# A change to a kernel

A Trainium2 kernel in raw Bass. Each change is traced through the code before it is run; then its result is given, and at the end why.

## The inputs

From the reference program:

~~~python
kernel_name = 'mk_conv_attn_hybrid_d2_conv_nchw128_r2_aab419'
~~~

The reference program's inputs, by name, type and shape:

~~~text
x: float32 [4, 64, 32, 32]
L0_conv_W_in_f: float32 [64, 256]
L0_conv_conv_w_f: float32 [128, 2]
L0_conv_conv_b_f: float32 [128]
L0_conv_W_x_f: float32 [128, 40]
L0_conv_W_dt_f: float32 [8, 128]
L0_conv_b_dt_f: float32 [128]
L0_conv_A_log_f: float32 [128, 16]
L0_conv_D_f: float32 [128]
L0_conv_W_out_f: float32 [128, 64]
L0_conv_W_in_b: float32 [64, 256]
L0_conv_conv_w_b: float32 [128, 2]
L0_conv_conv_b_b: float32 [128]
L0_conv_W_x_b: float32 [128, 40]
L0_conv_W_dt_b: float32 [8, 128]
L0_conv_b_dt_b: float32 [128]
L0_conv_A_log_b: float32 [128, 16]
L0_conv_D_b: float32 [128]
L0_conv_W_out_b: float32 [128, 64]
L0_conv_gn_gamma: float32 [64]
L0_conv_gn_beta: float32 [64]
L1_attn_Wq: float32 [64, 64]
L1_attn_Wk: float32 [64, 64]
L1_attn_Wv: float32 [64, 64]
L1_ffn_sigma: float32 [16]
L1_ffn_phi: float32 [2048, 16]
L1_ffn_M_u: float32 [4, 3, 64, 64]
L1_ffn_M_phi_plus: float32 [4, 16, 64, 64]
L1_ffn_M_phi_minus: float32 [4, 16, 64, 64]
L1_ffn_log_weights: float32 [4]
L1_ffn_gumbel: float32 [4]
~~~

## The kernel

This version passes the check below. Parts that the changes do not touch are left out, as marked.

~~~python
from contextlib import ExitStack
import concourse.bass as bass
from concourse import mybir
F32 = mybir.dt.float32
BF16 = mybir.dt.bfloat16
F32R = mybir.dt.float32r
ALU = mybir.AluOpType
ACT = mybir.ActivationFunctionType
AX = mybir.AxisListType
B = 4
C = 64
L = 1024
H = 512
D = 128
N = 16
R = 8
GROUP = 16
GN_EPS = 1e-5
LN_EPS = 1e-5
DIRS = "fb"
# ... lines 21 to 25 left out
SPAN = 2 * 128
# ... lines 27 to 37 left out
DT_ROW = PARTS * BC
BC_ROW = DT_ROW - BC
BC_DEEP = 4
POOL_STATES = (2, 5, 9, 15)
SHARE = len(POOL_STATES)
SHARE_AHEAD = 3
def at_least(engine, semaphore, count):
    if isinstance(count, int) and count <= 0:
        return
    engine.wait_ge(semaphore, count)
class Shared:
    pass
def attention_tensors(nc, ctx):
    def sb(name, shape, dt=F32):
        return ctx.enter_context(nc.sbuf_tensor(name, shape, dt))
    a = Shared()
    a.ident = sb("ident", [128, 128])
# ... lines 55 to 62 left out
    a.minus_half = sb("minus_half", [128, TILES])
    a.qk = sb("qk", [128, 4, L], F32R)
    a.q_parts, a.k_high, a.q_row, a.k_one = (a.qk[:, j, :] for j in range(4))
    a.k_low = sb("k_low", [128, L], F32R)
    a.v_one = sb("v_one", [128, TILES, C + 1])
    names = "zeros consts weights_in idents"
    a.zeros, a.consts, a.weights_in, a.idents = [ctx.enter_context(nc.semaphore(f"a_{name}")) for name in names.split()]
    return a
def norm_tensors(nc, ctx):
    def sb(name, shape, dt=F32):
        return ctx.enter_context(nc.sbuf_tensor(name, shape, dt))
# ... lines 74 to 124 stand in the diff
                         bias=g.gn[:, 5:6]).then_inc(g.act_ready, 1)
TOKEN_NORM = 5
def center_tokens(nc, dve, semaphore, count, v, cen, sq, small, lo=0, hi=TILES):
    v, cen, sq, small = v[:, lo:hi, :], cen[:, lo:hi, :], sq[:, lo:hi, :], small[:, :, lo:hi]
    def chain(step, instruction):
        instruction.then_inc(semaphore, 1)
        dve.wait_ge(semaphore, count + step)
    chain(1, nc.vector.tensor_reduce(small[:, 0, :], v, AX.X, ALU.add))
    chain(2, nc.vector.scalar_tensor_tensor(out=cen, in0=small[:, 0, :].unsqueeze(2).to_broadcast([128, hi - lo, C]),
                                            scalar=-1.0 / C, in1=v, op0=ALU.mult, op1=ALU.add))
    chain(3, nc.vector.tensor_tensor(sq, cen, cen, ALU.mult))
    chain(4, nc.vector.tensor_reduce(small[:, 1, :], sq, AX.X, ALU.add))
    nc.vector.tensor_scalar(small[:, 1, :], small[:, 1, :], 1.0 / C, LN_EPS, ALU.mult, ALU.add).then_inc(semaphore, 1)
def mamba_stage(nc, ins, a, g, e, x1):
    with ExitStack() as ctx:
        def sb(name, shape, dt=F32):
            return ctx.enter_context(nc.sbuf_tensor(name, shape, dt))
        def sem(name):
            return ctx.enter_context(nc.semaphore(name))
        x_pair = sb("x_pair", [2 * C, B, L + 1])
        x_flat = x_pair.rearrange("c b t -> c (b t)")
        packed_in = [sb(f"packed_in_{d}", [2 * C, 3, D]) for d in DIRS]
        w_in, taps, w_gate = ([p[:, j, :] for p in packed_in] for j in range(3))
# ... lines 148 to 152 left out
        cols = [p[:, DT_ROW + R + C + N:] for p in packed_inner]
        w_dt = [sb(f"w_dt_{d}", [128, D]) for d in DIRS]
        a_neg = [sb(f"a_neg_{d}", [D, N]) for d in DIRS]
        ident = a.ident
        xc = [sb(f"xc_{d}", [D, L]) for d in DIRS]
        gate = [sb(f"gate_{d}", [D, L]) for d in DIRS]
# ... lines 159 to 162 left out
        z_raw = sb("z_raw", [D, L])
        soft = sb("soft", [D, L])
        rectified = sb("rectified", [D, L])
        minus_ident = sb("minus_ident", [128, 128])
        skip = [sb(f"skip_{d}", [D, D]) for d in DIRS]
        one_plus = sb("one_plus", [D, L])
# ... lines 169 to 175 left out
        mixed = g.mixed
        xn_t = z_raw[0:C, :]
        cen, sq = (soft[:, j * H:(j + 1) * H].rearrange("p (i c) -> p i c", c=C) for j in range(2))
        xn = one_plus[:, 0:H].rearrange("p (i c) -> p i c", c=C)
        ps_x = ctx.enter_context(nc.psum_tensor("ps_x", [128, L], F32))
        ps_d = ctx.enter_context(nc.psum_tensor("ps_d", [128, L], F32))
        ps_y = ctx.enter_context(nc.psum_tensor("ps_y", [128, L], F32))
        ps_w = ctx.enter_context(nc.psum_tensor("ps_w", [128, L], F32))
        names = """weights_in x_in z_taken consts w_conv_ready a_ready bc_out
# ... lines 185 to 197 stand in the diff
         ) = [sem(name) for name in names.split()]
        first_in = [sem(f"first_in_{d}") for d in DIRS]
        b_in = [sem(f"b_in_{i}") for i in range(BC_DEEP)]
        c_in = [sem(f"c_in_{i}") for i in range(BC_DEEP)]
# ... lines 202 to 208 stand in the diff
            return LAST_SHARE if last else POOL_STATES
        def driven_before(u, s, last=False):
            return (N - SHARE) * u + s - sum(p < s for p in shared(last))
        def shared_before(u, s, last=False):
            return SHARE * u + sum(p < s for p in shared(last))
        def halves(t):
            return [t[:, h * H:(h + 1) * H] for h in range(L // H)]
        with nc.Block() as block:
            @block.sync
            def _(sp):
                src = ins["x"].rearrange("b c t -> c b t")
                def load_x(lo, hi, done):
                    sp.dma_start(x_pair[0:C, lo:hi, 0:L], src[:, lo:hi, :]).then_inc(done, 16)
                    sp.dma_start(x_pair[C:, lo:hi, 1:], src[:, lo:hi, :]).then_inc(done, 16)
                sp.dma_start(packed_in[0][:, :, :], ins["packed_in_f"]).then_inc(first_in[0], 16)
# ... lines 224 to 246 left out
                def drive_done(u, s):
                    if s in shared(u == 2 * B - 1):
                        sp.wait_ge(share_ready, shared_before(u, s, u == 2 * B - 1) + 1)
                    else:
                        sp.wait_ge(drive_ready, driven_before(u, s, u == 2 * B - 1) + 1)
                def spread(wide, row, done):
                    sp.dma_start(wide[:, :], bass.AP(bc_rows.tensor, row * L, [[0, 128], [1, L]])).then_inc(done, 16)
# ... lines 254 to 257 left out
                def spread_c(u, i, s):
                    at_least(sp, prod_ready, u * N + s - BC_DEEP + 1)
                    spread(c_wide[s % BC_DEEP], i * 2 * N + N + s, c_in[s % BC_DEEP])
                def unit(u, i):
                    sp.wait_ge(bc_out, 16 * (u + 1))
                    for s in range(N):
                        spread_b(u, i, s)
                        if u or s:
                            before, state = divmod(u * N + s - 1, N)
# ... lines 267 to 286 stand in the diff
                for i, (part, value) in enumerate(((a.mask[:, :, :, :], 0.0), (a.mask_t[:, :, :, :], 0.0),
                                                   (a.v_one[:, :, C:C + 1], 1.0), (e.quarter[:, :], 0.25))):
                    nc.gpsimd.memset(part, value).then_inc(a.zeros, 1)
                pool.wait_ge(a.zeros, 4)
                for parity in range(2):
                    nc.gpsimd.affine_select(out=a.mask[:, parity, :, :], in_=a.mask[:, parity, :, :],
                                            compare_op=ALU.is_ge, fill=MASKED, base=parity,
                                            pattern=[[-1, 2], [-2, 128]], channel_multiplier=2).then_inc(a.consts, 1)
                    nc.gpsimd.affine_select(out=a.mask_t[:, parity, :, :], in_=a.mask_t[:, parity, :, :],
                                            compare_op=ALU.is_ge, fill=MASKED, base=-parity,
                                            pattern=[[1, 2], [2, 128]], channel_multiplier=-2).then_inc(a.consts, 1)
                pool.wait_ge(a.consts, 4)
                pool.wait_ge(e.logits_in, 16 * 3)
                nc.gpsimd.tensor_tensor(e.sigma4[:, :], e.sigma[:, :], e.quarter[:, :], ALU.pow).then_inc(e.softmax_ready, 1)
                def residual(b):
                    pool.wait_ge(g.act_ready, b + 1)
                    nc.gpsimd.tensor_tensor(x1[:, bass.ds(b * L, L)], mixed[:, :], x_flat[0:C, bass.ds(b * (L + 1), L)],
                                            ALU.add).then_inc(g.x1_ready, 1)
                def share(u, s):
                    pool.wait_ge(dtx_kept, u + 1)
                    pool.wait_ge(b_in[s % BC_DEEP], 16 * (u * (N // BC_DEEP) + s // BC_DEEP + 1))
                    nc.gpsimd.tensor_tensor(drive[:, :], dtx[:, :], b_wide[s % BC_DEEP][:, :], ALU.mult).then_inc(share_ready, 1)
                def batch(b, first=False, last=False):
                    for i in range(2):
                        u = 2 * b + i
                        for s in range(N):
# ... lines 313 to 316 left out
                            nc.gpsimd.tensor_tensor(prod[k % PAIR][:, :], hidden[k % DEEP][:, :],
                                                    c_wide[s % BC_DEEP][:, :], ALU.mult).then_inc(prod_ready, 1)
                            if s + SHARE_AHEAD in shared(last and i == 1):
                                share(u, s + SHARE_AHEAD)
# ... lines 321 to 327 stand in the diff
                            if i == 1 and last and s == 5:
                                pool.wait_ge(ln_step, TOKEN_NORM)
                                nc.gpsimd.tensor_tensor(a.small[:, 2, :], a.small[:, 1, :], a.minus_half[:, :],
                                                        ALU.pow).then_inc(ln_rstd, 1)
                pool.wait_ge(first_in[0], FIRST[0])
                pool.wait_ge(x_in, X_LOADS)
                share(0, POOL_STATES[0])
# ... lines 335 to 339 left out
            def _(pe):
                def project(i, b, w, done, ps=ps_w):
                    for h, out in enumerate(halves(ps)):
                        mm = nc.tensor.matmul(out, w, x_flat[:, bass.ds(b * (L + 1) + i + h * H, H)], start=True, stop=True)
                    mm.then_inc(done, 1)
# ... lines 345 to 358 left out
                def dt_in(u, i):
                    pe.wait_ge(dt_low_ready, u + 1)
                    for h, out in enumerate(halves(ps_w)):
                        mm = nc.tensor.matmul(out, w_dt[i][DT_ROW:DT_ROW + R + 1, :],
                                              halves(dt_low)[h][DT_ROW:DT_ROW + R + 1, :], start=True, stop=True)
                    mm.then_inc(dt_psum_ready, 1)
                def add_part(w, part, start=False, stop=False):
                    for h, out in enumerate(halves(ps_w)):
# ... lines 367 to 378 stand in the diff
                def sum_states(n, k, u):
                    s = k % N
                    if s == 0:
                        at_least(pe, gated_ready, u)
                        for h, out in enumerate(halves(ps_y)):
                            nc.tensor.matmul(out, skip[k // N][:, :], halves(xc[k // N])[h], start=True, stop=False)
                    pe.wait_ge(prod_ready, n + 1)
                    for h, out in enumerate(halves(ps_y)):
                        mm = nc.tensor.matmul(out, ident[:, :], halves(prod[k % PAIR])[h], start=False, stop=(s == N - 1))
                    mm.then_inc(prod_summed, 1)
                def out_product(b):
                    pe.wait_ge(gated_ready, 2 * b + 2)
# ... lines 391 to 395 left out
                def batch(b, first=False, last=False):
                    for i in range(2):
                        u = 2 * b + i
                        for s in range(N):
# ... lines 400 to 405 left out
                            if not (last and i == 1):
# ... lines 407 to 418 left out
                                if s == 10:
                                    scanned(u, POOL_STATES[2])
                                    dt_in(v, j)
                                if s == 12:
                                    softplus_low(v, j)
                                if s == 13:
                                    softplus_high(v, j)
# ... lines 426 to 432 stand in the diff
                                                 x1[:, SPAN * delta + parity:SPAN * (delta + 1):2], ident[0:C, 0:C])
                    mm.then_inc(tok_psum, 1)
                def normed():
                    pe.wait_ge(xn_ready, 1)
                    pe.wait_ge(tok_ready, 1)
                    scanned(2 * B - 1, LAST_SHARE[-1])
                    for t in range(TILES):
                        mm = nc.tensor.transpose(ps_w[0:C, t * 128:(t + 1) * 128], xn[:, t, :], ident[:, :])
# ... lines 441 to 453 left out
                def values():
                    pe.wait_ge(k_ready, 1)
                    for t in range(TILES):
                        mm = nc.tensor.matmul(ps_w[:, t * C:(t + 1) * C], xn_t[:, t * 128:(t + 1) * 128], a.wv[:, :],
                                              start=True, stop=True)
                    mm.then_inc(v_psum, 1)
                first_attention = {2: tokens, 8: normed, 11: queries, 14: keys}
                pe.wait_ge(consts, CONSTS)
# ... lines 462 to 475 stand in the diff
                batch(B - 1, last=True)
                for k in range(2 * N - Y_LAG, 2 * N):
                    sum_states(2 * N * (B - 1) + k, k, 2 * B - 1)
                values()
                pe.wait_ge(v_ready, 1)
# ... lines 481 to 489 stand in the diff
                    at_least(act, dtx_ready, u - 1)
                    at_least(act, prod_summed, N * (u - 2) + 1)
                    nc.scalar.activation(xc[i][:, :], ps_w[:, :], ACT.Silu, bias=cols[i][:, 0:1]).then_inc(xc_ready, 1)
                def silu_gate(u, i, norm=None):
                    act.wait_ge(z_taken, u)
                    at_least(act, gated_ready, u - 1)
                    nc.scalar.activation(gate[i][:, :], z_raw[:, :], ACT.Silu).then_inc(gate_ready, 1)
                    if norm is not None:
                        norm_silu(nc, act, g, norm)
                    nc.scalar.preload_act_table_set("natural_log_exp_and_others")
# ... lines 500 to 530 stand in the diff
                    at_least(act, share_ready, SHARE * u)
                    nc.scalar.activation(dtx[:, :], ps_x[:, :], ACT.Copy).then_inc(dtx_kept, 1)
                def decay_of(u, i, s):
                    n, k = u * N + s, i * N + s
                    act.wait_ge(dt_ready, u + 1)
                    at_least(act, hidden_ready, n - DEEP + 1)
                    nc.scalar.activation(decay[k % DEEP][:, :], dt[i][:, :], ACT.Exp,
                                         scale=a_neg[i][:, s:s + 1]).then_inc(decay_ready, 1)
                def shared_decay_of(u, i, s, taken, count):
                    at_least(act, taken, count)
                    at_least(act, hidden_ready, u * N + s - 2)
                    nc.scalar.activation(ps_w[:, :], dt[i][:, :], ACT.Exp,
                                         scale=a_neg[i][:, s:s + 1]).then_inc(share_decay, 1)
                def batch(b, first=False, last=False):
                    for i in range(2):
                        u = 2 * b + i
                        v, j = u + 1, 1 - i
                        final = last and i == 1
                        for s in range(N):
                            t = s + AHEAD
                            if t < N and t not in shared(final):
                                decay_of(u, i, t)
                            if t >= N and not final:
# ... lines 554 to 559 stand in the diff
                                    nc.scalar.activation(a.tok[:, :, :].rearrange("p i c -> p (i c)"), ps_w[:, 0:H],
                                                         ACT.Copy).then_inc(tok_ready, 1)
                                    shared_decay_of(u, i, LAST_SHARE[0], tok_ready, 1)
                                if s == 6:
                                    norm_silu(nc, act, g, b - 1)
                                    nc.scalar.preload_act_table_set("natural_log_exp_and_others")
                                if s == 9:
                                    act.wait_ge(xnt_psum, 1)
                                    nc.scalar.activation(xn_t, ps_w[0:C, :], ACT.Copy).then_inc(xnt_ready, 1)
                                if s == 12:
                                    act.wait_ge(q_psum, 1)
                                    nc.scalar.activation(a.q_parts[:, :], ps_w[:, :], ACT.Copy,
                                                         scale=float(C) ** -0.5).then_inc(q_high_ready, 1)
                                if s == 15:
                                    act.wait_ge(k_psum, 1)
                                    nc.scalar.activation(a.k_high[:, :], ps_w[:, :], ACT.Copy).then_inc(k_high_ready, 1)
                                continue
                            if first and i == 0 and s == 1:
                                act.wait_ge(e.w_step, 2)
# ... lines 579 to 587 stand in the diff
                            if s == 10:
                                softplus_exp(v, j)
                            if s == 11:
                                softplus_ln(v, j)
# ... lines 592 to 622 stand in the diff
                nc.scalar.activation(a.ident_bf[:, :], ident[:, :], ACT.Copy).then_inc(a.idents, 1)
                batch(0, first=True)
                with act.Fori(1, B - 1) as b:
                    batch(b)
                batch(B - 1, last=True)
# ... lines 628 to 637 stand in the diff
                    at_least(dve, out_ready, b if i == 0 else b - 1)
                    nc.vector.tensor_tensor(gated[i][:, :], ps_y[:, :], gate[i][:, :], ALU.mult).then_inc(gated_ready, 1)
                def drive_step(u, s, final):
                    at_least(dve, hidden_ready, u * N + s - ((s - 1) % N in shared(final and s)))
                    dve.wait_ge(b_in[s % BC_DEEP], 16 * (u * (N // BC_DEEP) + s // BC_DEEP + 1))
                    nc.vector.tensor_tensor(ps_d[:, :], ps_x[:, :], b_wide[s % BC_DEEP][:, :], ALU.mult).then_inc(drive_ready, 1)
                def scan_step(u, i, s, final):
                    n, k = u * N + s, i * N + s
                    at_least(dve, prod_ready, n - DEEP + 1)
                    order = slice(None) if i == 0 else slice(None, None, -1)
                    if s in shared(final):
                        dve.wait_ge(share_decay, shared_before(u, s, final) + 1)
                        dve.wait_ge(share_ready, shared_before(u, s, final) + 1)
                        left, right = ps_w, drive
                    else:
                        dve.wait_ge(decay_ready, driven_before(u, s, final) + 1)
                        dve.wait_ge(drive_ready, driven_before(u, s, final) + 1)
                        left, right = decay[k % DEEP], ps_d
                    nc.vector.tensor_tensor_scan(hidden[k % DEEP][:, order], left[:, order], right[:, order], 0.0, ALU.mult,
                                                 ALU.add).then_inc(hidden_ready, 1)
# ... lines 658 to 664 left out
                def split_q():
                    dve.wait_ge(q_high_ready, 1)
                    nc.vector.scalar_tensor_tensor(out=a.q_parts[C:, :], in0=ps_w[C:, :], scalar=float(C) ** -0.5,
                                                   in1=a.q_parts[C:, :].bitcast(F32), op0=ALU.mult,
                                                   op1=ALU.subtract).then_inc(q_ready, 1)
                    nc.vector.tensor_copy(a.q_row[0:C, :], a.q_parts[0:C, :].bitcast(F32)).then_inc(q_ready, 1)
                def split_k():
                    dve.wait_ge(k_high_ready, 1)
                    nc.vector.tensor_tensor(a.k_low[:, :], ps_w[:, :], a.k_high[:, :].bitcast(F32),
                                            ALU.subtract).then_inc(k_ready, 1)
                    dve.wait_ge(k_ready, 1)
                    nc.vector.tensor_copy(a.k_one[0:C, :], a.k_low[0:C, :].bitcast(F32)).then_inc(k_ready, 1)
                def take_values():
                    dve.wait_ge(v_psum, 1)
                    nc.vector.tensor_copy(a.v_one[:, :, 0:C], ps_w[:, 0:H].rearrange("p (i c) -> p i c", i=TILES)
                                          ).then_inc(v_ready, 1)
                first_attention = {4: center_x, 6: norm_x, 13: split_q}
                def batch(b, first=False, last=False):
# ... lines 683 to 702 stand in the diff
                                first_attention[s]()
                dve.wait_ge(first_in[0], FIRST[0])
                nc.vector.tensor_tensor(w_conv[0][:, :], w_in[0], taps[0], ALU.mult).then_inc(w_conv_ready, 1)
                dve.wait_ge(consts, CONSTS)
                dve.wait_ge(weights_in, WEIGHTS)
                for i in range(2):
                    nc.vector.tensor_scalar(a_log[i], a_log[i], A_LOG_MAX, None, ALU.min).then_inc(a_log_ready, 1)
                dve.wait_ge(first_in[1], FIRST[1])
                nc.vector.tensor_tensor(w_conv[1][:, :], w_in[1], taps[1], ALU.mult).then_inc(w_conv_ready, 1)
# ... lines 712 to 721 stand in the diff
                batch(B - 1, last=True)
                u = 2 * B - 1
# ... lines 724 to 726 left out
def attention_stage(nc, ins, a, g, e, x1, x2, u_all, u_high, u_low):
    with ExitStack() as ctx:
        def sb(name, shape, dt=F32):
            return ctx.enter_context(nc.sbuf_tensor(name, shape, dt))
        def sem(name):
            return ctx.enter_context(nc.semaphore(name))
        ident, tok, small = a.ident, a.tok, a.small
        q_parts, k_high, q_row, k_one, k_low, v_one = a.q_parts, a.k_high, a.q_row, a.k_one, a.k_low, a.v_one
        xs = sb("xs", [C, L])
# ... lines 736 to 777 left out
        def halves(t):
            return [t[:, h * H:(h + 1) * H] for h in range(L // H)]
# ... lines 780 to 782 left out
                batch(b)
            batch(B - 1, last=True)
# ... lines 785 to 790 stand in the diff
                def rstd(b):
                    pool.wait_ge(ln_step, TOKEN_NORM * b)
                    nc.gpsimd.tensor_tensor(small[:, 2, :], small[:, 1, :], a.minus_half[:, :], ALU.pow).then_inc(ln_rstd, 1)
                def rstd2(n, lo=0, hi=TILES):
                    pool.wait_ge(ln2_step, TOKEN_NORM * (n + 1))
                    nc.gpsimd.tensor_tensor(small2[:, 2, lo:hi], small2[:, 1, lo:hi], a.minus_half[:, lo:hi],
                                            ALU.pow).then_inc(ln2_rstd, 1)
                nc.gpsimd.memset(neg_max[:, :, 0:C].bitcast(F32), 0.0).then_inc(zeroed, 1)
                nc.gpsimd.memset(e.rows.bitcast(F32), 0.0).then_inc(e.rows_step, 1)
                norm_rstd(nc, pool, g, a.minus_half, B - 1)
                rstd(1)
                pool.wait_ge(g.act_ready, B)
                nc.gpsimd.tensor_tensor(x1[:, (B - 1) * L:], g.mixed[:, :], x1[:, (B - 1) * L:], ALU.add).then_inc(g.x1_ready, 1)
# ... lines 804 to 814 left out
            def _(pe):
                def tokens(b):
# ... lines 817 to 819 left out
                    for i in range(TILES):
                        delta, parity = divmod(i, 2)
                        rows = xs[:, SPAN * delta + parity:SPAN * (delta + 1):2]
# ... lines 823 to 832 left out
                def project(b):
                    pe.wait_ge(xnt_ready, 2 * b)
                    at_least(pe, part_ready, PIECES * b)
                    for first, w, done in ((0, a.wq, q_psum), (2, a.wk, k_psum)):
                        for h in range(2):
                            mm = nc.tensor.matmul(ps_s[:, first + h, :], w[:, :, :].rearrange("d j e -> d (j e)"),
                                                  halves(xn_t)[h], start=True, stop=True)
                        mm.then_inc(done, 1)
# ... lines 841 to 943 left out
                pe.wait_ge(a.consts, 4)
                pe.wait_ge(a.idents, 2)
                pe.wait_ge(zeroed, 1)
                all_batches(pe, batch)
            @block.scalar
# ... lines 949 to 955 stand in the diff
                    act.wait_ge(tok_psum, b)
                    at_least(act, tok_res_ready, b)
                    nc.scalar.activation(tok[:, :, :].rearrange("p i c -> p (i c)"), ps_s[:, NEXT, :],
                                         ACT.Copy).then_inc(tok_ready, 1)
                def take_normed(b, h):
                    act.wait_ge(xnt_psum, 2 * (b - 1) + h + 1)
                    at_least(act, v_psum, b - 1)
                    nc.scalar.activation(halves(xn_t)[h], ps_s[0:C, NEXT, :], ACT.Copy).then_inc(xnt_ready, 1)
                def take_qk(b):
                    at_least(act, st_ready, BLOCKS_T * b)
                    act.wait_ge(q_psum, b)
                    nc.scalar.activation(q_parts[:, :].rearrange("p (h n) -> p h n", h=2), ps_s[:, 0:2, :],
                                         ACT.Copy, scale=float(C) ** -0.5).then_inc(q_high_ready, 1)
# ... lines 969 to 995 left out
                def batch(b, first=False, last=False):
# ... lines 997 to 1019 left out
                        if not last and n in (8, 10):
                            take_normed(b + 1, (n - 8) // 2)
# ... lines 1022 to 1027 stand in the diff
                with act.Fori(1, B - 1) as b:
                    batch(b)
                batch(B - 1, last=True)
# ... lines 1031 to 1033 left out
            def _(dve):
                wide = [128, TILES, C]
                def center_x(b):
                    dve.wait_ge(tok_ready, b)
                    center_tokens(nc, dve, ln_step, TOKEN_NORM * (b - 1), tok, cen, sq, small)
                def norm_x(b):
                    dve.wait_ge(ln_rstd, b)
# ... lines 1041 to 1097 left out
                def output(b, d):
# ... lines 1099 to 1105 left out
                    for j in range(2):
                        last = nc.vector.scalar_tensor_tensor(out=tok2[:, 2 * d + j, :], in0=got[:, j, 0:C],
# ... lines 1108 to 1142 left out
def weight_tensors(nc, ctx):
    def sb(name, shape, dt=F32):
        return ctx.enter_context(nc.sbuf_tensor(name, shape, dt))
# ... lines 1146 to 1159 left out
def expert_tensors(nc, ctx, e):
    def sb(name, shape, dt=F32):
        return ctx.enter_context(nc.sbuf_tensor(name, shape, dt))
# ... lines 1163 to 1168 left out
    e.rows = spare[:, 0:4 * PADS].bitcast(F32R).rearrange("k (r j) -> k r j", r=4)
# ... lines 1170 to 1204 left out
def expert_weights(nc, dve, e):
    def chain(semaphore, count, instruction):
        chain_on(dve, semaphore, count, instruction)
# ... lines 1208 to 1273 left out
def expert_stage(nc, ins, att, e, x2, u_all, u_high, u_low, out):
# ... lines 1275 to 1283 left out
    with ExitStack() as ctx:
        def sb(name, shape, dt=F32):
            return ctx.enter_context(nc.sbuf_tensor(name, shape, dt))
        def sem(name):
            return ctx.enter_context(nc.semaphore(name))
# ... lines 1289 to 1309 left out
        with nc.Block() as block:
# ... lines 1311 to 1339 left out
            def _(pe):
# ... lines 1341 to 1344 left out
                def convolve(slot, q, source):
# ... lines 1346 to 1348 left out
                    for half in range(2):
                        for delta in range(2 * half + 2):
# ... lines 1351 to 1354 left out
                            for term, (wp, dp) in enumerate(TERMS):
                                rows = bass.AP(hankel, dp * row + H - 1 + first - lo,
# ... lines 1357 to 1361 left out
                def mix(slot):
                    weights = e.block_mix[slot].rearrange("p n l w e -> p n l (w e)")
                    data = [stacks[slot][:, ::1 - 2 * lag, :, lag, :] for lag in range(2)]
# ... lines 1365 to 1522 left out
def kernel(**inputs):
# ... lines 1524 to 1530 left out
    for d in DIRS:
        w_in, conv_w, w_x = given[f"W_in_{d}"], given[f"conv_w_{d}"], given[f"W_x_{d}"]
        tap = [np.broadcast_to(conv_w[:, j], (C, D)) for j in range(2)]
        rows = [np.stack([w_in[:, :D], tap[1], w_in[:, D:]], axis=1),
# ... lines 1535 to 1556 left out
~~~

## The check

Each version is built for the chip and then run in the instruction-level simulator with its race detector on. The run must end, and the outputs must be finite and agree with the reference within bounds. A version can fail by a data race, a semaphore race, a deadlock, NaN or inf, wrong values, a read of memory that it has not written, or a refusal by the build. The simulator fills memory that was never written with NaN and refuses most reads of bytes that still belong to an earlier tile.

## Change 1, to the kernel above

~~~diff
--- before.py
+++ after.py
@@ -74,51 +74,49 @@
     g = Shared()
     g.cols = sb("gn_cols", [C, 2])
     g.mixed = sb("mixed", [C, L])
-    g.bn = sb("bn", [C, 2, 6])
-    g.stats = sb("stats", [C, 32])
-    g.stats_t = sb("stats_t", [C, 32])
-    g.group_t = sb("group_t", [C, 2])
-    g.group_w = sb("group_w", [C, 32])
-    g.group = sb("group", [C, 32])
-    g.gn = sb("gn", [C, 6])
-    names = "aggregate mixed_ready step rstd_ready ready act_ready x1_ready"
-    (g.aggregate, g.mixed_ready, g.step, g.rstd_ready, g.ready, g.act_ready,
+    g.sums = sb("gn_sums", [C, 2])
+    g.group = sb("gn_group", [C, GROUP, 2])
+    g.gn = sb("gn", [C, 7])
+    g.rows = nc.dram_tensor("gn_rows", (C, 2), F32, kind="Internal").ap()
+    names = "mixed_ready squared_ready rows_out rows_in step rstd_ready ready act_ready x1_ready"
+    (g.mixed_ready, g.squared_ready, g.rows_out, g.rows_in, g.step, g.rstd_ready, g.ready, g.act_ready,
      g.x1_ready) = [ctx.enter_context(nc.semaphore(f"gn_{name}")) for name in names.split()]
     return g
-GN_STEPS = 12
+GN_STEPS = 5
+GN_COUNT = GROUP * L
+def norm_squares(nc, act, g, b, junk, data):
+    act.wait_ge(g.mixed_ready, b + 1)
+    nc.scalar.activation(junk, data, ACT.Square, scale=GN_COUNT ** -0.5,
+                         accum_out=g.sums[:, 1:2]).then_inc(g.squared_ready, 1)
+def store_sums(sp, g, b):
+    sp.wait_ge(g.squared_ready, b + 1)
+    sp.dma_start(g.rows, g.sums[:, :]).then_inc(g.rows_out, 16)
+def load_sums(sp, g, b):
+    sp.wait_ge(g.rows_out, 16 * (b + 1))
+    at_least(sp, g.step, GN_STEPS * b)
+    sp.dma_start(g.group[:, :, :], bass.AP(g.rows.tensor, 0, [[2 * GROUP, C // GROUP], [0, GROUP], [1, 2 * GROUP]])
+                 ).then_inc(g.rows_in, 16)
 def norm_stats(nc, dve, g, b):
-    gn, group, stats = g.gn, g.group, g.stats
+    gn = g.gn
     def chain(step, instruction):
         instruction.then_inc(g.step, 1)
         dve.wait_ge(g.step, GN_STEPS * b + step)
-    dve.wait_ge(g.mixed_ready, b + 1)
-    for h in range(2):
-        chain(h + 1, nc.vector.bn_stats(g.bn[:, h, :], g.mixed[:, h * H:(h + 1) * H]))
-    dve.sem_inc(g.aggregate, 1)
-    chain(3, nc.vector.bn_aggr(stats[:, 0:2], g.bn[:, :, :].rearrange("c a b -> c (a b)")))
-    chain(4, nc.vector.scalar_tensor_tensor(out=stats[:, 1:2], in0=stats[:, 0:1], scalar=stats[:, 0:1],
-                                            in1=stats[:, 1:2], op0=ALU.mult, op1=ALU.add))
-    chain(5, nc.vector.transpose(g.stats_t[:, :], stats[:, :]))
-    chain(6, nc.vector.tensor_reduce(g.group_t[:, :], g.stats_t[:, :].rearrange("c (g k) -> c g k", k=GROUP),
-                                     AX.X, ALU.add))
-    chain(7, nc.vector.tensor_scalar(g.group_w[:, :].rearrange("c (g k) -> c g k", k=GROUP),
-                                     g.group_t[:, :].unsqueeze(2).to_broadcast([C, 2, GROUP]),
-                                     1.0 / GROUP, None, ALU.mult))
-    chain(8, nc.vector.transpose(group[:, :], g.group_w[:, :]))
-    chain(9, nc.vector.tensor_scalar(gn[:, 1:2], group[:, 0:1], group[:, 0:1], -1.0, ALU.mult, ALU.mult))
-    chain(10, nc.vector.tensor_scalar(gn[:, 2:3], gn[:, 1:2], group[:, 1:2], GN_EPS, ALU.add, ALU.add))
+    dve.wait_ge(g.rows_in, 16 * (b + 1))
+    chain(1, nc.vector.tensor_reduce(gn[:, 0:2], g.group[:, :, :].rearrange("c k t -> c t k"), AX.X, ALU.add))
+    chain(2, nc.vector.tensor_scalar(gn[:, 2:3], gn[:, 0:1], gn[:, 0:1], -1.0 / GN_COUNT ** 2, ALU.mult, ALU.mult))
+    nc.vector.tensor_scalar(gn[:, 3:4], gn[:, 2:3], gn[:, 1:2], GN_EPS, ALU.add, ALU.add).then_inc(g.step, 1)
 def norm_rstd(nc, pool, g, minus_half, b):
-    pool.wait_ge(g.step, GN_STEPS * b + 10)
-    nc.gpsimd.tensor_tensor(g.gn[:, 3:4], g.gn[:, 2:3], minus_half[0:C, 0:1], ALU.pow).then_inc(g.rstd_ready, 1)
+    pool.wait_ge(g.step, GN_STEPS * b + 3)
+    nc.gpsimd.tensor_tensor(g.gn[:, 3:4], g.gn[:, 3:4], minus_half[0:C, 0:1], ALU.pow).then_inc(g.rstd_ready, 1)
 def norm_scale(nc, dve, g, b):
     gn = g.gn
     def chain(step, instruction):
         instruction.then_inc(g.step, 1)
         dve.wait_ge(g.step, GN_STEPS * b + step)
     dve.wait_ge(g.rstd_ready, b + 1)
-    chain(11, nc.vector.tensor_scalar(gn[:, 4:5], gn[:, 3:4], g.cols[:, 0:1], None, ALU.mult))
-    chain(12, nc.vector.tensor_scalar(gn[:, 1:2], g.group[:, 0:1], gn[:, 4:5], -1.0, ALU.mult, ALU.mult))
-    nc.vector.tensor_scalar(gn[:, 5:6], gn[:, 1:2], g.cols[:, 1:2], None, ALU.add).then_inc(g.ready, 1)
+    chain(4, nc.vector.tensor_scalar(gn[:, 4:5], gn[:, 3:4], g.cols[:, 0:1], None, ALU.mult))
+    chain(5, nc.vector.tensor_scalar(gn[:, 6:7], gn[:, 0:1], gn[:, 4:5], -1.0 / GN_COUNT, ALU.mult, ALU.mult))
+    nc.vector.tensor_scalar(gn[:, 5:6], gn[:, 6:7], g.cols[:, 1:2], None, ALU.add).then_inc(g.ready, 1)
 def norm_silu(nc, act, g, b):
     act.wait_ge(g.ready, b + 1)
     nc.scalar.activation(g.mixed[:, :], g.mixed[:, :], ACT.Silu, scale=g.gn[:, 4:5],
@@ -185,13 +183,13 @@
             decay_ready drive_ready hidden_ready prod_ready prod_summed xp_ready xc_ready
             z_ready gate_ready xdb_ready dt_low_ready
             dt_psum_ready abs_ready exp_ready ln_ready relu_ready dt_ready dtx_ready dtx_kept gated_ready
-            out_ready a_log_ready one_plus_ready minus_one_ready dt_summed share_ready share_decay diag_ready tok_psum tok_ready ln_step ln_rstd xn_ready
+            out_ready a_log_ready one_plus_ready minus_one_ready dt_summed share_ready share_decay diag_ready minus_ready z_kept sum_step tok_psum tok_ready ln_step ln_rstd xn_ready
             xnt_psum xnt_ready q_psum q_high_ready q_ready k_psum k_high_ready k_ready v_psum v_ready"""
         (weights_in, x_in, z_taken, consts, w_conv_ready, a_ready, bc_out,
          decay_ready, drive_ready, hidden_ready, prod_ready, prod_summed, xp_ready, xc_ready,
          z_ready, gate_ready, xdb_ready, dt_low_ready,
          dt_psum_ready, abs_ready, exp_ready, ln_ready, relu_ready, dt_ready, dtx_ready, dtx_kept,
-         gated_ready, out_ready, a_log_ready, one_plus_ready, minus_one_ready, dt_summed, share_ready, share_decay, diag_ready,
+         gated_ready, out_ready, a_log_ready, one_plus_ready, minus_one_ready, dt_summed, share_ready, share_decay, diag_ready, minus_ready, z_kept, sum_step,
          tok_psum, tok_ready, ln_step,
          ln_rstd, xn_ready, xnt_psum, xnt_ready, q_psum, q_high_ready, q_ready, k_psum, k_high_ready,
          k_ready, v_psum, v_ready,
@@ -202,7 +200,7 @@
         FIRST = 16 * 3, 16
         WEIGHTS = 16 * (2 * 3 + 1)
         X_LOADS = 16 * 2
-        CONSTS = 8
+        CONSTS = 7
         AHEAD = 2
         LAST_SHARE = POOL_STATES[1:2]
         def shared(last):
@@ -267,20 +265,25 @@
                             spread_c(before, before % 2, state)
                         if s == 12 and u < 2 * B - 1:
                             store_rows(u + 1, 1 - i)
+                        if i == 1 and u > 1:
+                            if s == 5:
+                                store_sums(sp, g, u // 2 - 1)
+                            if s == 7:
+                                load_sums(sp, g, u // 2 - 1)
                 store_rows(0, 0)
                 for u in range(2 * B):
                     unit(u, u % 2)
                 spread_c(2 * B - 1, 1, N - 1)
             @block.gpsimd
             def _(pool):
-                zeros = [x_pair[C:, :, 0:1], x_pair[0:C, :, L:], ident[:, :], g.stats[:, :]]
+                zeros = [x_pair[C:, :, 0:1], x_pair[0:C, :, L:], ident[:, :]]
                 for i, part in enumerate(zeros):
                     nc.gpsimd.memset(part, 0.0).then_inc(consts, 1)
                     pool.wait_ge(consts, i + 1)
                 nc.gpsimd.memset(dt_low[DT_ROW:, :], 1.0).then_inc(consts, 1)
+                pool.wait_ge(consts, 4)
+                nc.gpsimd.memset(a.k_one[C:C + 2, :].bitcast(F32), 1.0).then_inc(consts, 1)
                 pool.wait_ge(consts, 5)
-                nc.gpsimd.memset(a.k_one[C:C + 2, :].bitcast(F32), 1.0).then_inc(consts, 1)
-                pool.wait_ge(consts, 6)
                 nc.gpsimd.memset(a.minus_half[:, :], -0.5).then_inc(consts, 1)
                 nc.gpsimd.affine_select(out=ident[:, :], in_=ident[:, :], compare_op=ALU.not_equal, fill=1.0,
                                         base=0, pattern=[[-1, 128]], channel_multiplier=1).then_inc(consts, 1)
@@ -321,7 +324,7 @@
                             if s + SHARE_AHEAD - N in shared(last and i == 0) and not (last and i == 1):
                                 share(u + 1, s + SHARE_AHEAD - N)
                             if i == 1 and not first:
-                                if s == 2:
+                                if s == 4:
                                     norm_rstd(nc, pool, g, a.minus_half, b - 1)
                                 if s == 8:
                                     residual(b - 1)
@@ -367,12 +370,12 @@
                         mm = nc.tensor.matmul(out, w[:, :], halves(part)[h], start=start, stop=stop)
                     return mm
                 def softplus_low(u, i):
-                    pe.wait_ge(relu_ready, u + 1)
+                    pe.wait_ge(relu_ready, u)
                     pe.wait_ge(exp_ready, u + 2)
                     add_part(ident, soft, start=True)
                     add_part(ident, rectified)
                 def softplus_high(u, i):
-                    pe.wait_ge(minus_one_ready, u + 1)
+                    pe.wait_ge(minus_one_ready, u)
                     add_part(minus_ident, one_plus)
                     pe.wait_ge(ln_ready, u + 1)
                     add_part(ident, dt[i], stop=True).then_inc(dt_summed, 1)
@@ -426,7 +429,7 @@
                             elif s in first_attention:
                                 first_attention[s]()
                 def tokens():
-                    pe.wait_ge(g.mixed_ready, B - 1)
+                    pe.wait_ge(g.squared_ready, B - 1)
                     for t in range(TILES):
                         delta, parity = divmod(t, 2)
                         mm = nc.tensor.transpose(ps_w[:, t * C:(t + 1) * C],
@@ -462,14 +465,13 @@
                 pe.wait_ge(first_in[0], FIRST[0])
                 pe.wait_ge(w_conv_ready, 1)
                 project(0, 0, w_conv[0][:, :], xp_ready)
-                project(0, 0, w_gate[0], z_ready, ps=ps_y)
                 pe.wait_ge(weights_in, WEIGHTS)
                 low_rank(0, 0)
                 dt_in(0, 0)
-                pe.wait_ge(diag_ready, 3)
-                softplus_low(0, 0)
-                softplus_high(0, 0)
-                pe.wait_ge(gate_ready, 1)
+                project(0, 0, w_gate[0], z_ready, ps=ps_y)
+                pe.wait_ge(diag_ready, 2)
+                pe.wait_ge(minus_ready, 1)
+                pe.wait_ge(z_kept, 1)
                 batch(0, first=True)
                 with pe.Fori(1, B - 1) as b:
                     batch(b)
@@ -481,9 +483,10 @@
                 out_product(B - 1)
             @block.scalar
             def _(act):
-                def take_z(u, i):
+                def take_z(u, i, first=False):
                     act.wait_ge(z_ready, u + 1)
-                    at_least(act, gate_ready, u)
+                    if not first:
+                        at_least(act, gate_ready, u)
                     nc.scalar.activation(z_raw[:, :], ps_w[:, :], ACT.Copy).then_inc(z_taken, 1)
                 def silu_input(u, i):
                     act.wait_ge(xp_ready, u + 1)
@@ -500,31 +503,34 @@
                 def norm_take(b):
                     act.wait_ge(out_ready, b + 1)
                     at_least(act, g.x1_ready, b)
-                    nc.scalar.activation(mixed[:, :], ps_w[0:C, :], ACT.Copy).then_inc(g.mixed_ready, 1)
+                    at_least(act, g.rows_out, 16 * b)
+                    nc.scalar.activation(mixed[:, :], ps_w[0:C, :], ACT.Copy, accum_out=g.sums[:, 0:1]).then_inc(g.mixed_ready, 1)
                 def take_low(u, i):
                     act.wait_ge(xdb_ready, u + 1)
                     at_least(act, dt_psum_ready, u)
                     at_least(act, bc_out, 16 * u)
                     nc.scalar.activation(dt_low[BC_ROW:DT_ROW + R, :], ps_w[BC_ROW:DT_ROW + R, :],
                                          ACT.Copy).then_inc(dt_low_ready, 1)
-                def softplus_exp(u, i):
+                def softplus_exp(u, i, first=False):
                     act.wait_ge(dt_psum_ready, u + 1)
-                    at_least(act, dt_summed, u)
+                    at_least(act, dt_summed, u - 1)
                     nc.scalar.activation(soft[:, :], ps_w[:, :], ACT.Abs).then_inc(abs_ready, 1)
-                    nc.scalar.activation(rectified[:, :], ps_w[:, :], ACT.Relu).then_inc(relu_ready, 1)
+                    if not first:
+                        nc.scalar.activation(rectified[:, :], ps_w[:, :], ACT.Relu).then_inc(relu_ready, 1)
                     act.wait_ge(abs_ready, u + 1)
                     nc.scalar.activation(soft[:, :], soft[:, :], ACT.Exp, scale=-1.0).then_inc(exp_ready, 1)
-                def softplus_ln(u, i):
+                def softplus_ln(u, i, first=False):
                     act.wait_ge(exp_ready, u + 2)
                     nc.scalar.activation(one_plus[:, :], soft[:, :], ACT.Identity, bias=1.0).then_inc(one_plus_ready, 1)
                     act.wait_ge(one_plus_ready, u + 1)
                     at_least(act, hidden_ready, N * (u - 1))
                     at_least(act, dtx_ready, u - 1)
                     nc.scalar.activation(dt[i][:, :], one_plus[:, :], ACT.Ln).then_inc(ln_ready, 1)
-                    act.wait_ge(ln_ready, u + 1)
-                    nc.scalar.activation(one_plus[:, :], one_plus[:, :], ACT.Copy, bias=-1.0).then_inc(minus_one_ready, 1)
+                    if not first:
+                        act.wait_ge(ln_ready, u + 1)
+                        nc.scalar.activation(one_plus[:, :], one_plus[:, :], ACT.Copy, bias=-1.0).then_inc(minus_one_ready, 1)
                 def take_dt(u, i):
-                    act.wait_ge(dt_summed, u + 1)
+                    act.wait_ge(dt_summed, u)
                     nc.scalar.activation(dt[i][:, :], ps_w[:, :], ACT.Copy).then_inc(dt_ready, 1)
                 def keep_dtx(u):
                     act.wait_ge(dtx_ready, u + 1)
@@ -554,6 +560,7 @@
                                 decay_of(v, j, t - N)
                             if s == 0 and i == 1 and not first:
                                 norm_take(b - 1)
+                                norm_squares(nc, act, g, b - 1, ps_w[0:C, :], ps_w[0:C, :])
                             if final:
                                 if s == 3:
                                     act.wait_ge(tok_psum, 1)
@@ -579,9 +586,12 @@
                                 nc.scalar.activation(e.w[:, 2, :], e.w[:, 0, :], ACT.Exp,
                                                      bias=e.w[:, 1, 0:1]).then_inc(e.softmax_ready, 1)
                             if s == 4:
-                                take_z(v, j)
+                                take_z(v, j, first=first and i == 0)
                             if s == 6:
                                 silu_input(v, j)
+                                if first and i == 0:
+                                    act.wait_ge(z_kept, 1)
+                                    nc.scalar.activation(gate[0][:, :], gate[0][:, :], ACT.Silu).then_inc(gate_ready, 1)
                                 silu_gate(v, j, norm=(b - 1 if i == 1 and not first else None))
                             if s == 8:
                                 take_low(v, j)
@@ -592,31 +602,31 @@
                             if s == 13:
                                 take_dt(v, j)
                             if s == 0:
-                                shared_decay_of(u, i, POOL_STATES[0], g.mixed_ready, b if i == 1 else b - 1)
+                                shared_decay_of(u, i, POOL_STATES[0], g.squared_ready, b if i == 1 else b - 1)
                             if s == 4:
                                 shared_decay_of(u, i, POOL_STATES[1], z_taken, v)
                             if s == 8:
                                 shared_decay_of(u, i, POOL_STATES[2], dt_low_ready, v + 1)
-                            if s == 13:
-                                shared_decay_of(u, i, POOL_STATES[3], dt_ready, v + 1)
                             if s == N - 2:
+                                shared_decay_of(u, i, POOL_STATES[3], dtx_ready, v + 1)
                                 keep_dtx(v)
+                nc.scalar.preload_act_table_set("silu_and_others")
                 act.wait_ge(weights_in, WEIGHTS)
                 silu_input(0, 0)
-                act.wait_ge(z_ready, 1)
-                nc.scalar.activation(gate[0][:, :], ps_y[:, :], ACT.Silu).then_inc(gate_ready, 1)
                 nc.scalar.preload_act_table_set("natural_log_exp_and_others")
                 take_low(0, 0)
                 act.wait_ge(a_log_ready, 2)
                 for i in range(2):
                     last = nc.scalar.activation(a_neg[i][:, :], a_log[i], ACT.Exp)
                 last.then_inc(exp_ready, 1)
-                softplus_exp(0, 0)
-                softplus_ln(0, 0)
-                take_dt(0, 0)
+                softplus_exp(0, 0, first=True)
+                softplus_ln(0, 0, first=True)
+                act.wait_ge(z_ready, 1)
+                nc.scalar.activation(gate[0][:, :], ps_y[:, :], ACT.Copy).then_inc(z_kept, 1)
                 act.wait_ge(a_ready, 2)
                 for s in range(AHEAD):
                     decay_of(0, 0, s)
+                act.wait_ge(drive_ready, 1)
                 keep_dtx(0)
                 act.wait_ge(consts, CONSTS)
                 nc.scalar.activation(a.ident_r[:, :], ident[:, :], ACT.Copy).then_inc(a.idents, 1)
@@ -628,10 +638,25 @@
                 norm_take(B - 1)
             @block.vector
             def _(dve):
+                def first_dt():
+                    dve.wait_ge(exp_ready, 2)
+                    nc.vector.scalar_tensor_tensor(out=z_raw[:, :], in0=ps_w[:, :], scalar=0.0, in1=soft[:, :],
+                                                   op0=ALU.max, op1=ALU.add).then_inc(sum_step, 1)
+                    dve.wait_ge(one_plus_ready, 1)
+                    dve.wait_ge(sum_step, 1)
+                    nc.vector.scalar_tensor_tensor(out=z_raw[:, :], in0=one_plus[:, :], scalar=-1.0, in1=z_raw[:, :],
+                                                   op0=ALU.add, op1=ALU.subtract).then_inc(sum_step, 1)
+                    dve.wait_ge(ln_ready, 1)
+                    dve.wait_ge(sum_step, 2)
+                    nc.vector.tensor_tensor(dt[0][:, :], dt[0][:, :], z_raw[:, :], ALU.subtract).then_inc(dt_ready, 1)
+                    dve.wait_ge(dt_ready, 1)
+                    nc.vector.tensor_tensor(ps_x[:, :], dt[0][:, :], xc[0][:, :], ALU.mult).then_inc(dtx_ready, 1)
+                    dve.wait_ge(dtx_ready, 1)
                 def dt_x(u, i):
                     dve.wait_ge(dt_ready, u + 1)
-                    at_least(dve, dtx_kept, u)
-                    nc.vector.tensor_tensor(ps_x[:, :], dt[i][:, :], xc[i][:, :], ALU.mult).then_inc(dtx_ready, 1)
+                    dve.wait_ge(dtx_kept, u)
+                    dve.wait_ge(drive_ready, driven_before(u - 1, N - 2) + 1)
+                    nc.vector.tensor_tensor(ps_x[:, :], ps_w[:, :], xc[i][:, :], ALU.mult).then_inc(dtx_ready, 1)
                 def gate_of(u, i, b):
                     dve.wait_ge(prod_summed, N * (u + 1))
                     dve.wait_ge(gate_ready, u + 1)
@@ -683,20 +708,26 @@
                     for i in range(2):
                         u = 2 * b + i
                         final = last and i == 1
-                        dve.wait_ge(dtx_kept, u + 1)
+                        if not (first and i == 0):
+                            dve.wait_ge(dtx_kept, u + 1)
                         for s in range(N):
-                            if s not in shared(final):
+                            if first and i == 0 and s == 1:
+                                dve.wait_ge(dtx_kept, 1)
+                            if s in shared(final):
+                                if s + 1 < N:
+                                    drive_step(u, s + 1, final)
+                            elif (s - 1) not in shared(final):
                                 drive_step(u, s, final)
-                            scan_step(u, i, s, final)
                             if s == N - 2 and not final:
                                 dt_x(u + 1, 1 - i)
-                            if s == 1 and not (first and i == 0):
+                            if s == 2 and not (first and i == 0):
                                 gate_of(u - 1, 1 - i, b)
                             if i == 1 and not first:
-                                if s == 2:
+                                if s == 5:
                                     norm_stats(nc, dve, g, b - 1)
-                                if s == 4:
+                                if s == 7:
                                     norm_scale(nc, dve, g, b - 1)
+                            scan_step(u, i, s, final)
                             if first and i == 0 and s in (0, 3):
                                 (expert_logits if s == 0 else expert_weights)(nc, dve, e)
                             if final and s in first_attention:
@@ -712,10 +743,10 @@
                 dve.wait_ge(exp_ready, 1)
                 for i in range(2):
                     nc.vector.tensor_scalar(a_neg[i][:, :], a_neg[i][:, :], -1.0, None, ALU.mult).then_inc(a_ready, 1)
-                nc.vector.tensor_scalar(minus_ident[:, :], ident[:, :], -1.0, None, ALU.mult).then_inc(diag_ready, 1)
+                nc.vector.tensor_scalar(minus_ident[:, :], ident[:, :], -1.0, None, ALU.mult).then_inc(minus_ready, 1)
                 for i in range(2):
                     nc.vector.tensor_scalar(skip[i][:, :], ident[:, :], cols[i][:, 1:2], None, ALU.mult).then_inc(diag_ready, 1)
-                dt_x(0, 0)
+                first_dt()
                 batch(0, first=True)
                 with dve.Fori(1, B - 1) as b:
                     batch(b)
@@ -785,6 +816,8 @@
         with nc.Block() as block:
             @block.sync
             def _(sp):
+                store_sums(sp, g, B - 1)
+                load_sums(sp, g, B - 1)
                 load_expert_weights(sp, ins, e)
             @block.gpsimd
             def _(pool):
@@ -949,7 +982,9 @@
             def _(act):
                 def take_x(b):
                     at_least(act, tok_psum, b - 1)
-                    if not isinstance(b, int):
+                    if isinstance(b, int):
+                        act.wait_ge(g.squared_ready, B)
+                    else:
                         act.wait_ge(g.x1_ready, B)
                     nc.scalar.activation(xs[:, :], x1[:, bass.ds(b * L, L)], ACT.Copy).then_inc(xs_ready, 1)
                 def take_tokens(b):
@@ -1022,6 +1057,7 @@
                     if not last:
                         take_qk(b + 1)
                     take_output(b, 1)
+                norm_squares(nc, act, g, B - 1, xs[:, :], g.mixed[:, :])
                 batch(0, first=True)
                 norm_silu(nc, act, g, B - 1)
                 nc.scalar.preload_act_table_set("natural_log_exp_and_others")
~~~

### Trace

1. Hunks in order.
 - Norm tensors and `norm_*`: bn and transpose buffers go; `g.sums`, `g.group` [64,16,2], `g.gn` [64,7] and DRAM `g.rows` come. `GN_STEPS` is 5.
 - Names: `minus_ready z_kept sum_step` added. `CONSTS` 8→7.
 - SP: store and load of sums at s=5 and s=7. Pool: zeros list, `norm_rstd` at s=4.
 - PE: softplus counts drop by one, `tokens` waits on squares, z goes to `ps_y` after `dt_in`.
 - ACT: `take_z`, accumulators, softplus of unit 0, late `gate[0]`, shared decay 15 after `dtx_ready`, start-up order.
 - DVE: `first_dt`, `dt_x` from `ps_w`, early drives, moved gate and norm steps.
 - Attention stage: sums for batch 3, squares into `xs`, `take_x` wait.

2. Norm arithmetic. `scale=GN_COUNT ** -0.5` makes each Square x²/n, so the group sum is E[x²]. gn0 is Σx, gn2 is −Σx²-of-sum/n² (that is, −mean²), gn3 is E[x²]−mean²+eps. gn6 = Σx·scale·(−1/n) = −mean·scale. The same result as the old chain.

3. Does the load AP put the right rows in each partition? Source `[[32,4],[0,16],[1,32]]` walks group g, repeat r, then 16 rows × 2. Destination partition 16g+r takes 32 elements in (k,t) order. Both hold 2048 elements; every partition gets its group's 16 pairs. The shapes differ, (4,16,32) against (64,16,2); no printed line shows the builder's rule on that. This stays a small risk.

4. Step counts. `norm_stats` increments three times, `norm_scale` twice: 5 per batch, and `ready` separately. Pool waits 5b+3; the chain waits are 5b+1, +2, +4, +5. Counts agree for b=0 (3) and b=3 (18). gn3 is rewritten by Pool in place, and DVE waits `rstd_ready` before reading.

5. Can `g.rows` be overwritten while the former load reads it? `store_sums(b)` needs `squared_ready` b+1; ACT's `norm_take(b)` first waits `x1_ready` b, which follows `act_ready`, `ready`, and so `rows_in` of b−1. Closed. `g.sums` is guarded by `at_least(act, g.rows_out, 16 * b)`, and the square waits `mixed_ready` on the same engine. `g.group` is guarded by `g.step` 5b.

6. In-place Square on `ps_w[0:C]`: ACT has PSUM ports for both, fp32, one engine. The next ACT write, shared decay 2, waits `squared_ready` b when i=1. `tokens` on PE waits `squared_ready` B−1=3, reached after norm b=2. No bank overlap.

7. Constants: three zeros, `dt_low`, wait 4, `k_one`, wait 5, `minus_half`, `affine_select`: total 7. `ident` is zeroed third, before the select. Matches.

8. Start-up. `exp_ready` is 1 after `a_neg`, 2 after unit 0's Exp. `first_dt` waits 2, so ACT's Abs has finished with `ps_w`; Relu is skipped, and ACT touches `ps_w` no more there. z_raw = relu+soft; then (one_plus−1)−z_raw; dt = ln − that = ln + relu + soft − (one_plus−1). This equals the old PE sum. Each same-engine dependency has its wait (`sum_step` 1, 2, `dt_ready` 1, `dtx_ready` 1).

9. PE's first writes to `ps_y`: z project, copied by ACT to `gate[0]` with `z_kept`; PE waits `z_kept` before `batch(0)`, so the skip matmul into `ps_y` follows. `minus_ident` has `minus_ready`, the two skips `diag_ready` 2.

10. Renumbered counts. Unit 1 brings the first `relu_ready`, `minus_one_ready`, `dt_summed`: 1. PE waits u=1, `take_dt(1)` waits 1, `softplus_exp(2)` waits 1. `soft`, `one_plus`, `z_raw` rewritten for unit 1 come after ACT's `keep_dtx(0)`, which waited `dtx_ready` 1. `dt_ready` increments come from DVE (1), then ACT (2), ordered by the same wait. `take_z(1)` skips `gate_ready`; its `z_raw` has no earlier gate reader. `gate[0]` Silu at s=6 waits `z_kept` and gives 1, `silu_gate(1)` gives 2.

11. `ps_x` bank: DVE drive 0 and ACT's copy. `act.wait_ge(drive_ready, 1)` puts the copy after; DVE waits `dtx_kept` 1 at s=1 before drive 1. Between them is scan 0, which uses `ps_d` and `decay`. SP needs only `dt_low_ready`, the `bc_out` of its own row store and a free slot for b 0. No cycle.

12. `dt_x(v)` at s=14: drive 14 is issued just before; `driven_before(u,14)+1` = 12u+14−3+1 = 12u+12, all drives. State 15 uses SBUF `dtx`. `dtx_kept` v means the former copy is done. It reads `ps_w` after `dt_ready` v+1, so ACT's read is over. Shared decay 15 overwrites `ps_w` only after `dtx_ready` v+1. One PSUM input each.

13. Does that order lock? `dt_x` waits `take_dt` at ACT s=13, which waits PE's sum; scans 0..13 were issued earlier. ACT at s=14 then needs hidden 16u+13 and `share_ready` 4v; share 15 was issued by Pool at its s=12. Scan 15 follows. No cycle in the printed lines; `Y_LAG` and `DEEP` are left out.

14. Early drives: at shared s=2 drive 3 waits hidden 16u+3−1=16u+2, scans 0,1. Scan 2 uses `ps_w` and `drive`, not `ps_d`. At s=3 it is not repeated. s=15 drives nothing, and s=0 drives since −1 is not shared. In the final unit only 5 is shared, so drive 6 moves.

15. Norm inside unit i=1. SP s=5: b5, c4, store. s=6: b6, c5. s=7: b7, c6 (prod ≥ 16u+3), load. DVE at s=5 has issued scans 0..4 and drive 6, then waits `rows_in`. Slot 3 for b7 needs drive 3, done. Pool stops at s=4 after prod 4, then runs rstd. ACT's s=6 silu waits `ready`, given at DVE s=7 before scan 7; scans 5 and 6 need decay 6 (ACT s=4) and shared decay 5 (ACT s=4, or s=3 in the final unit). The final unit's `center_x` at 4, `norm_x` at 6 fit Pool's s=5 step. No cycle.

16. `gate_of` at s=2 comes after scans 0,1, as before. `out_product` then writes `ps_w`; its waits are partly left out.

17. Attention stage: the square writes `xs` as junk; `take_x(1)` waits `squared_ready` 4 before overwriting. The in-place silu on `mixed` follows `ready`, after the square. The DVE call of `norm_stats(3)` is left out.

18. Weighing: no fault followed. The riskiest new access is `dt_x` reading `ps_w`, closed by shared decay 15's wait on `dtx_ready` v+1. Residual risk is the DMA shape and unseen lines. The forecast is that it passes.

Verdict before the run: it passes the check (chance of passing: 76 in 100).

### Result

The version passed the check. It also gave the right result on a Trainium2 chip.

## Why change 1 passed

A near version failed with a data race:

~~~text
RaceCondition: Single-core race (core 0)
READ(ps_x) without proper synchronization with prior op WRITE(ps_x) which is DVE instruction #13, but this READ is only synchronized with DVE instructions through #12.
Prior Instruction I-2507 : DVE TensorTensor wait:S[dt_ready]>=1 out=[dt.float32@ps_x_set:[[1024, 128], [1, 1024]]] in=[dt.float32@dt_f_set:[[1024, 128], [1, 1024]], dt.float32@xc_f_set:[[1024, 128], [1, 1024]]] op=AluOpType.mult  update:S[dtx_ready]++1
[cut]
~~~

From that version to this one:

~~~diff
--- before.py
+++ after.py
@@ -430,5 +430,5 @@
                                 first_attention[s]()
                 def tokens():
-                    pe.wait_ge(g.mixed_ready, B - 1)
+                    pe.wait_ge(g.squared_ready, B - 1)
                     for t in range(TILES):
                         delta, parity = divmod(t, 2)
@@ -652,4 +652,5 @@
                     dve.wait_ge(dt_ready, 1)
                     nc.vector.tensor_tensor(ps_x[:, :], dt[0][:, :], xc[0][:, :], ALU.mult).then_inc(dtx_ready, 1)
+                    dve.wait_ge(dtx_ready, 1)
                 def dt_x(u, i):
                     dve.wait_ge(dt_ready, u + 1)
@@ -711,4 +712,6 @@
                             dve.wait_ge(dtx_kept, u + 1)
                         for s in range(N):
+                            if first and i == 0 and s == 1:
+                                dve.wait_ge(dtx_kept, 1)
                             if s in shared(final):
                                 if s + 1 < N:
@@ -716,6 +719,4 @@
                             elif (s - 1) not in shared(final):
                                 drive_step(u, s, final)
-                            if first and i == 0 and s == 0:
-                                dve.wait_ge(dtx_kept, 1)
                             if s == N - 2 and not final:
                                 dt_x(u + 1, 1 - i)
~~~

The easiest place to break is the start of unit 0. `first_dt` writes `ps_x` on DVE, and `drive_step(0, 0, ...)` on the same engine reads it. Formerly `dve.wait_ge(dtx_kept, u + 1)` stood before every drive, and ACT's `keep_dtx(0)` had itself waited for `dtx_ready`. The change skips that wait for unit 0 (`if not (first and i == 0)`) and makes ACT wait for `drive_ready` 1 first, so drive 0 needs its own ordering: the closing `dve.wait_ge(dtx_ready, 1)` in `first_dt`.

The near version lacks this line. Its message names the writer, the DVE multiply of `dt_f` and `xc_f` into `ps_x` (DVE #13), and a READ synchronized only through #12. That fits the `dt_ready` wait covering the preceding subtract. The reader is cut, but of the printed readers of `ps_x` only drive 0 is left open: ACT's copy waits for `dtx_ready`, and in the near version too every later drive follows a `dtx_kept` wait. The rule is in the message, and the Trainium skill's VectorE page agrees: DRAIN does not make a same-engine read-after-write safe.

The other `ps_x` hazard, drives against ACT's copy, is closed by `act.wait_ge(drive_ready, 1)` and by `dve.wait_ge(dtx_kept, 1)` at s=1, before drive 1. Likewise `tokens` waits for `squared_ready`, since Square still uses `ps_w` after `mixed_ready`; no run shown here has the weaker wait as its only fault.

The trace in hindsight. Step 8 decided it by listing `dtx_ready` 1 among the same-engine waits, with step 11 ordering drive 0, ACT's copy and drive 1. Step 18 ranked `dt_x` reading `ps_w` as riskiest, while the near run broke on `ps_x`; the reasons given still close both. Step 6 also covers `tokens`. Recounts agree: `CONSTS` 7, `g.step` 18 for b=3, 12u+12 drives, hidden 16u+2 for drive 3, prod 16u+3 for c6. The result settles step 3's doubt over the DMA shapes, since the version built and gave right values. Step 13 rested partly on the left-out `Y_LAG` and `DEEP`, step 15 on the left-out body of `spread_b`, step 16 on left-out `out_product` waits, and step 17 on the left-out `norm_stats(3)` call.

To carry over. When a change lets a consumer run before a wait on another engine that used to cover it, check whether that wait also ordered a same-engine write and read, and find the line that now does.
